# Spacing instructions between the GpSimd feature gathers, with a small scratch tile, a shared semaphore and a re-sized SBUF arena

A Trainium2 kernel in raw Bass, reviewed for correctness before it was run.

## The reference

~~~python
import numpy as np
import jax
import jax.numpy as jnp
def _softmax(x, axis=-1):
    return jax.nn.softmax(x, axis=axis)
def _gelu(x):
    return jax.nn.gelu(x, approximate=True)
def _silu(x):
    return jax.nn.silu(x)
def _sigmoid(x):
    return jax.nn.sigmoid(x)
def _layernorm(x, axis=-1, eps=1e-05):
    m = jnp.mean(x, axis=axis, keepdims=True)
    v = jnp.var(x, axis=axis, keepdims=True)
    return (x - m) / jnp.sqrt(v + eps)
def _scatter_add(tgt, idx, src, axis=0):
    return tgt.at[idx].add(src)
def _segment_sum(src, seg, n):
    return jax.ops.segment_sum(src, seg, n)
kernel_name = 'mk_gnn_resnorm_d2_gnn_r16_fe69d6'
def setup_inputs(seed: int=0):
    np.random.seed(seed)
    _w = jnp.asarray
    def _rec_inputs():
        import jax
        import jax.numpy as jnp
        _gk = jax.random.key(seed)
        x = -0.0004402 + 1 * jax.random.normal(jax.random.fold_in(_gk, 1), (6250, 16), jnp.float32)
        src = jax.random.randint(jax.random.fold_in(_gk, 2), (200000,), 0, 6250, jnp.int32)
        dst = jax.random.randint(jax.random.fold_in(_gk, 3), (200000,), 0, 6250, jnp.int32)
        _o = jnp.argsort(dst, stable=True)
        src = src[_o]
        dst = dst[_o]
        edge_attr_16 = -3.57403e-05 + 0.999761 * jax.random.normal(jax.random.fold_in(_gk, 12), (200000, 16), jnp.float32)
        return (x, src, dst, edge_attr_16)
    x, src, dst, edge_attr_16 = _rec_inputs()
    def _L0_gnn_setup():
        import jax, jax.numpy as jnp
        import numpy as np
        N_NODES = 1875
        N_EDGES = 18750
        IN_FEATS = 16
        OUT_FEATS = 16
        EDGE_DIM = 16
        key = jax.random.key(seed)
        ks = jax.random.split(key, 8)
        feat = jax.random.normal(ks[0], (N_NODES, IN_FEATS), dtype=jnp.float32)
        efeat = jax.random.normal(ks[1], (N_EDGES, EDGE_DIM), dtype=jnp.float32)
        W_msg = jax.random.normal(ks[2], (EDGE_DIM, IN_FEATS * OUT_FEATS), dtype=jnp.float32) * 0.1
        b_msg = jnp.zeros((IN_FEATS * OUT_FEATS,), dtype=jnp.float32)
        W_attn = jax.random.normal(ks[3], (EDGE_DIM, IN_FEATS * OUT_FEATS), dtype=jnp.float32) * 0.1
        b_attn = jnp.zeros((IN_FEATS * OUT_FEATS,), dtype=jnp.float32)
        src = jax.random.randint(ks[4], (N_EDGES,), 0, N_NODES, dtype=jnp.int32)
        dst = jax.random.randint(ks[5], (N_EDGES,), 0, N_NODES, dtype=jnp.int32)
        return {'feat': feat, 'efeat': efeat, 'W_msg': W_msg, 'b_msg': b_msg, 'W_attn': W_attn, 'b_attn': b_attn, 'src': src, 'dst': dst}
    _L0_gnn_all = _L0_gnn_setup()
    _L0_gnn_in = {k: v for k, v in _L0_gnn_all.items() if k in ('W_msg', 'b_msg', 'W_attn', 'b_attn')}
    del _L0_gnn_all
    def _L1_gnn_setup():
        import jax, jax.numpy as jnp
        import numpy as np
        N_NODES = 6250
        N_EDGES = 200000
        D_FEAT = 16
        key = jax.random.key(seed)
        k1, k2, k3 = jax.random.split(key, 3)
        x = jax.random.normal(k1, (N_NODES, D_FEAT), dtype=jnp.float32)
        edge_index = jax.random.randint(k2, (2, N_EDGES), 0, N_NODES, dtype=jnp.int64)
        edge_attr = jax.random.normal(k3, (N_EDGES, D_FEAT), dtype=jnp.float32)
        return {'x': x, 'edge_index': edge_index, 'edge_attr': edge_attr}
    _L1_gnn_all = _L1_gnn_setup()
    _L1_gnn_in = {k: v for k, v in _L1_gnn_all.items() if k in ()}
    del _L1_gnn_all
    return {'x': x, 'src': src, 'dst': dst, 'edge_attr_16': edge_attr_16, 'L0_gnn_W_msg': _L0_gnn_in['W_msg'], 'L0_gnn_b_msg': _L0_gnn_in['b_msg'], 'L0_gnn_W_attn': _L0_gnn_in['W_attn'], 'L0_gnn_b_attn': _L0_gnn_in['b_attn']}
def reference(x, src, dst, edge_attr_16, L0_gnn_W_msg, L0_gnn_b_msg, L0_gnn_W_attn, L0_gnn_b_attn):
    import jax
    import jax.numpy as jnp
    def _L0_gnn_ref(feat, efeat, W_msg, b_msg, W_attn, b_attn, src, dst):
        import jax, jax.numpy as jnp
        import numpy as np
        N_NODES = 1875
        N_EDGES = 18750
        IN_FEATS = 16
        OUT_FEATS = 16
        EDGE_DIM = 16
        N, in_f = feat.shape
        E = efeat.shape[0]
        w_m = (efeat @ W_msg + b_msg).reshape(E, in_f, -1)
        w_a = (efeat @ W_attn + b_attn).reshape(E, in_f, -1)
        h_src = feat[src][:, :, None]
        e1 = w_m * h_src
        e2 = w_a * h_src
        seg_max = jax.ops.segment_max(e2, dst, num_segments=N)
        ex = jnp.exp(e2 - seg_max[dst])
        denom = jax.ops.segment_sum(ex, dst, num_segments=N)
        attn = ex / denom[dst]
        ft = jax.ops.segment_sum(e1 * attn, dst, num_segments=N)
        return ft.sum(axis=1)
    def _L1_gnn_ref(x, edge_index, edge_attr):
        import jax, jax.numpy as jnp
        import numpy as np
        N_NODES = 6250
        N_EDGES = 200000
        D_FEAT = 16
        nb_node = x.shape[0]
        dst = edge_index[1]
        sums = jax.ops.segment_sum(edge_attr, dst, num_segments=nb_node)
        counts = jax.ops.segment_sum(jnp.ones((edge_attr.shape[0],), dtype=edge_attr.dtype), dst, num_segments=nb_node)
        denom = jnp.where(counts > 0, counts, jnp.ones_like(counts))
        return sums / denom[:, None]
    edge_index = jnp.stack([src, dst])
    x = _layernorm(x + _L0_gnn_ref(x, edge_attr_16, L0_gnn_W_msg, L0_gnn_b_msg, L0_gnn_W_attn, L0_gnn_b_attn, src, dst), axis=-1)
    x = _layernorm(x + _L1_gnn_ref(x, edge_index, edge_attr_16), axis=-1)
    return x
_drawn_inputs = setup_inputs
def setup_inputs(seed=0):
    import zlib
    import numpy as np
    out = dict(_drawn_inputs(seed))
    spreads = {'L0_gnn_b_msg': (0.0, 0.1), 'L0_gnn_b_attn': (0.0, 0.1)}
    factors = {}
    for name, (base, spread) in spreads.items():
        noise = np.random.default_rng([zlib.crc32(name.encode()), seed]).standard_normal(out[name].shape)
        drawn = base * np.exp(spread * noise) if base else spread * noise
        out[name] = jnp.asarray(drawn.astype(out[name].dtype))
    for name, factor in factors.items():
        out[name] = (out[name] * factor).astype(out[name].dtype)
    return out
~~~

## The kernel before

This version passed the check below.

Parts that the change does not touch are left out, as marked.

~~~python
import concourse.bass as bass
from concourse import mybir
from contextlib import ExitStack
import math
N = 6250
E = 200000
L = 8
NC = 49
NP = 128 * NC
EB = 512
NB = 391
EC = 1563
EP = 128 * EC
CH = 32
NQ = 49
NT = 239
NS = NT
ARENA = 47824
RC = 240
NR = 128 * RC
RW = 64
DW = 640
MW = 640
ZROW = NR + RC
K = 100
BIG = -1.0e35
NONE = 100000.0
PADS = -1.0e25
LOW = -3.0e38
WIDE = 880.0
NQE = 4
def plan(upto):
    done, t = [-5, -1], 0
    while len(done) < NQ:
        if upto(t + 1) >= min(CH * (len(done) + 1), EC):
            done.append(t)
        else:
            t += 1
    cover = [max(q for q in range(NQ) if done[q] + 5 <= t) for t in range(RC)]
    return upto, {t: q for q, t in enumerate(done)}, cover
FULL = plan(lambda t: min(EC, 64 + 8 * t))
RCAPS = [56, 45, 43, 41, 40, 40, 39, 38, 38, 37, 37, 36, 36, 35, 35, 35, 34, 34, 34, 33, 33, 33, 32, 32, 32, 32, 31, 31, 31,
         30, 30, 30, 30, 29, 29, 29, 28, 28, 28, 27, 27, 26, 26, 25, 25, 24, 23, 22]
RANKS = [1, 2, 3, 4, 5, 0] + list(range(6, NC - 1))
CAPS = [38] + [RCAPS[x] for x in RANKS]
CAND = 8
RK1 = NC - 1
MAIN = NC - 13
REST = NC - MAIN
FINE = 8
BATCH = [(0, REST - 4), (REST - 4, REST - 2), (REST - 2, REST)]
DEG = [c + c % 2 for c in CAPS]
BINS = 64
LOB, HB = 21, 26
NBT = NB + 5
FAKE = 32 * (NP - N)
HALF = [0] + [12 + math.ceil(5.5 * math.sqrt(32 * c)) for c in range(1, NC + 1)]
WLO = max(h - 32 * c for c, h in enumerate(HALF))
CUTC = [1, CAND + 1, 28, NC + 1]
RUNLO = [WLO + 32 * c - HALF[c] for c in CUTC[0:3]]
RUNHI = [WLO + 32 * (c - 1) + HALF[c - 1] for c in CUTC[1:4]]
PART = [sum(c >= x for x in CUTC[1:3]) for c in range(NC + 1)]
BY_ACT = [c for c in range(1, NC + 1) if c % 5 in (2, 4)]
BY_DVE = [c for c in range(1, NC + 1) if c not in BY_ACT]
def sizes(d):
    return min((s for s in ([8] * e + [6] * f for e in range(9) for f in range(4)) if sum(s) == d), key=len)
GRP, FIRST, LAST = [], [], []
for k in range(NC):
    FIRST.append(len(GRP))
    for a, n in enumerate(sizes(DEG[k])):
        GRP.append((k, sum(sizes(DEG[k])[:a]), n, a))
    LAST.append(len(GRP) - 1)
NGR = len(GRP)
PAIR, FROM = [], []
for g in range(NGR):
    FROM.append(len(PAIR))
    PAIR += [(g, 2 * x) for x in range(GRP[g][2] // 2)]
FROM.append(len(PAIR))
RING = 64
AT, OLD, at, held = [], [], 0, []
for g in range(NGR):
    n = GRP[g][2]
    if at + n > RING:
        at = 0
    over = [h for h, lo, m in held if lo < at + n and at < lo + m]
    held = [(h, lo, m) for h, lo, m in held if h not in over] + [(g, at, n)]
    AT.append(at)
    OLD.append(max(over) if over else None)
    at += n
STEPS, MADE, USED, p, c = [], {}, {}, 0, 0
while c < NGR:
    i = len(STEPS)
    cons = c if MADE.get(LAST[GRP[c][0]], i) < i else None
    spare = cons is not None and p < NGR and i % 12 == 6 and c + 1 < NGR and p > LAST[GRP[c + 1][0]]
    prod = p if not spare and p < NGR and (OLD[p] is None or USED.get(OLD[p], i) <= i - 2) else None
    STEPS.append((prod, cons))
    if prod is not None:
# ... lines 98 to 102 left out
CUTS = [(0, 16), (16, 32), (32, RK1)]
FR = 80
# ... lines 105 to 123 left out
SEGS = [[g] for g in range(LAST[0] + 1)]
# ... lines 125 to 129 left out
HMS = [x + 1 for x, seg in enumerate(SEGS) for g in seg]
FINS = {USED[LAST[k]]: k for k in range(NC)}
NST = len(STEPS) + 4
NORMS = [p for p, c in STEPS].index(FIRST[MAIN + 4] + 2)
ADDS = [c for p, c in STEPS[-8:] if p is None]
def KEPT(n):
    return (n + 1) // 2
def gnn_kernel(nc, xt, dst, src, ea, eat, es, wc, cst, cst2, out):
    f32, bf16, i32 = mybir.dt.float32, mybir.dt.bfloat16, mybir.dt.int32
    ALU, ACT, AX = mybir.AluOpType, mybir.ActivationFunctionType, mybir.AxisListType
    RECD = nc.dram_tensor("rec_d", [EP, RW], i32, kind="Internal").ap()
    RTD = nc.dram_tensor("rt_d", [NR, 4], f32, kind="Internal").ap()
    NIDD = nc.dram_tensor("nid_d", [NR + 2], f32, kind="Internal").ap()
    E0D = nc.dram_tensor("e0_d", [NR], f32, kind="Internal").ap()
    CND = nc.dram_tensor("cn_d", [NR], f32, kind="Internal").ap()
    MKD = nc.dram_tensor("mk_d", [RC, MW], f32, kind="Internal").ap()
    FLD = nc.dram_tensor("fl_d", [2, RC], f32, kind="Internal").ap()
    FLGD = nc.dram_tensor("flg_d", [RC, L * 128], bf16, kind="Internal").ap()
    YD = nc.dram_tensor("y_d", [NP, 32], f32, kind="Internal").ap()
    DTD = nc.dram_tensor("dt_d", [ZROW + 1, DW], f32, kind="Internal").ap()
    ctx = ExitStack()
    with ctx:
        def sb(name, shape, dt=f32):
            return ctx.enter_context(nc.sbuf_tensor(name, shape, dt))
        def sem(name):
            return ctx.enter_context(nc.semaphore(name))
        AR = sb("AR", [128, ARENA])
        def arena(lowest=0):
            used = [lowest]
            def take(shape, dt=f32):
                size = math.prod(shape[1:])
                words = size // 2 if dt == bf16 else size
                lo = used[0]
                used[0] += words + words % 2
                assert used[0] <= ARENA, used[0]
                x = AR[0:shape[0], lo:lo + words]
                x = x if dt == f32 else x.bitcast(dt)
                dims = "abcd"[:len(shape) - 1]
                if len(shape) > 2:
                    x = x.rearrange(f"p ({' '.join(dims)}) -> p {' '.join(dims)}", **dict(zip(dims, shape[1:])))
                return x
            return take
        gen, reg = arena(), arena()
        prep = arena(ARENA - 25496)
        CUM = prep([128, HB, RK1])
        KI = prep([128, RK1], i32)
        OHK = prep([128, RK1, NC])
        RH = prep([128, RK1, 2, NC])
        OHQ = prep([128, RK1, 128])
        ONES = prep([128, 128])
        FB = prep([128, NB])
        JK = prep([128, 512])
        WF = prep([17, 512])
        WD = prep([17, 512])
        FLW = prep([1, 512], bf16)
        WH = prep([17, 3, 512], bf16)
        WSQ = prep([17, 512])
        BK = prep([128, EB])
        WRUN = [prep([128, hi - lo]) for lo, hi in zip(RUNLO, RUNHI)]
        FI, FF = WRUN[1][0:1, 0:NB].bitcast(i32), WRUN[2][0:1, 0:NB]
        JK2 = prep([128, 512])
        JKA = prep([128, 2, 512])
        CS2 = prep([128, 352])
        NB05, SCL, OFS, KKC = (CS2[:, 50 * x:50 * x + 50] for x in range(4))
        WWC, PADM, RPOS = CS2[:, 200:250], CS2[:, 250:299], CS2[:, 300:300 + NC]
        RAW = prep([128, 50])
        RAT = prep([128, 50])
        E5 = prep([128, 1])
        RI = prep([128, 3], i32)
        R0 = prep([128, 1], i32)
        SRC0 = prep([128, CAPS[0]], i32)
        KEY, KT, HOT = (prep([128, CAND]) for _ in range(3))
        KM, EC0 = (prep([128, 1]) for _ in range(2))
        RK = prep([128, RK1])
        WV = prep([1, 4])
        QE = EC // NQE + 1
        XLO = 16 * FR + 17 * max(DEG[0::3])
        XL = arena(XLO)([125, 800])
        chk = arena(XLO + 800)
        EAL = chk([128, 2, 16 * QE])
        SQ = chk([128, 2, 16, QE + 1], bf16)
        NRM = sb("NRM", [128, 8])
        WID = sb("WID", [1, 4])
        SELN = sb("SELN", [128, 1])
        SELD = sb("SELD", [128, 1])
        E0I = sb("E0I", [128, NC], i32)
        CS = sb("CS", [128, 884])
        IDN, TRI, E127 = CS[:, 0:128], CS[:, 128:256], CS[:, 256:257]
        NVAL, RID, IO8 = CS[:, 257:307], CS[:, 307:547], CS[:, 547:555]
        SENT, ONE = CS[0:1, 555:557], CS[0:1, 557:685]
        IOTA, CAPB = CS[:, 692:820], CS[:, 820 + LOB:820 + LOB + HB]
        KO = CS[:, 868:868 + CAND]
        IDB = sb("IDB", [128, 128], bf16)
        BC = sb("BC", [128, 50])
        QF = sb("QF", [128, 50])
        QI = sb("QI", [128, 50], i32)
        EM = gen([128, 3, L * 512])
        BF = RH.rearrange("p c v k -> p (c v k)")[:, 0:4096].rearrange("p (b e) -> p b e", b=8)
        CB = sb("CB", [128, 50])
        SS = sb("SS", [128, 50])
        DG = sb("DG", [128, NC])
        T1 = gen([128, NC])
        TI = gen([128, NC], i32)
        TJ = gen([128, NC], i32)
        NRW = gen([128, NC])
        INC = gen([128, NC])
        OFF = gen([128, 1])
        NV = gen([128, NC, 4])
        TOT = sb("TOT", [1, 1], i32)
        SI = gen([128, NC], i32)
        GI = gen([128, NC], i32)
        G1 = gen([128, NC])
        G2 = gen([128, NC])
        G3 = gen([128, NC])
        GJ = gen([128, NC], i32)
        GK = gen([128, NC], i32)
        ZR = gen([128, RC])
        FLGT = EM[0:120, 0, 0:1024].bitcast(bf16).rearrange("p (h j r) -> p h j r", h=2, j=L)
        M1 = EM[:, 2, 0:960]
        RT = EM[:, 2, 960:1920].rearrange("p (c w) -> p c w", w=4)
        F4 = EM[:, 2, 1920:2880].rearrange("p (w c) -> p w c", w=4)
        F5 = EM[:, 2, 2880:3840].rearrange("p (w c) -> p w c", w=4)
        CX = gen([4, 132])
        CT = gen([4, 128])
        CY = gen([128, 4])
        R1 = gen([128, RC])
        R2 = gen([128, RC])
        R3 = gen([128, RC])
        RE = gen([128, RC])
        RCN = gen([128, RC])
        RN = gen([128, RC])
        TN = gen([120, 2, 130])
        TE = gen([120, 2, 128])
        TC = gen([120, 2, 128])
        MKT = gen([120, 2, MW])
        FLT = gen([120, 2, 2])
        FLG2 = gen([128, 2, 2, RC])
        NID = gen([128, RC])
        E0 = gen([128, RC], i32)
        CNT = gen([128, RC])
        INV = EM[:, 0, 2176:4096].rearrange("p (c j) -> p c j", j=L)
        VAL = gen([128, RC, L])
        FLO = gen([128, RC, L])
        DI = gen([128, DW])
        WS = sb("WS", [K, 512], bf16)
        chunks = [(4096 * q, min(CH, EC - CH * q)) for q in range(NQ)]
        SR = gen([128, EC], i32)
        RB = gen([128, 2, CH, RW])
        REC = gen([128, 4, L * RW])
        HM = gen([128, 2, L * 16])
        LT = sb("LT", [K, 3, L * 128], bf16)
        MA = gen([128, 1024])
        MX = gen([128, 256])
        MF = gen([128, 256])
        MT = gen([128, 2, 256])
        MK = gen([128, 3, MW])
        MC = gen([128, RC, 4])
        U = gen([128, 4, 128])
        UA = gen([128, 128])
        DNS = gen([128, 4, DW])
        EV = gen([128, 3, L * 16])
        GC = 7
        NG = NC // GC
        EMF = EM[:, :, :].rearrange("p b e -> p (b e)")
        DTT = EMF[:, 0:2 * GC * DW].rearrange("p (b c w) -> p b c w", b=2, w=DW)
        RR = EMF[:, 2 * GC * DW:2 * GC * DW + 256 * GC]
        FLR = EMF[0:120, 0:4 * DW].rearrange("p (h k w) -> p h k w", h=2, w=DW)
        FXS = EMF[0:120, 4 * DW:6 * DW].rearrange("p (h w) -> p h w", w=DW)
        QW = 2 * RC
        SCR = [EMF[:, 4096 + QW * i:4096 + QW * i + QW] for i in range(16)]
        RSH = gen([128, 2, RC + 1])
        CSH = gen([128, 3, 2, RC + 1])
        RBF = RB[:, :, :, :].rearrange("p b c w -> p (b c w)")
        LN, TP = RBF[:, 0:256 * GC], RBF[:, 256 * GC:512 * GC]
        VALF = VAL[:, :, :].rearrange("p c j -> p (c j)")
        FT, SA = (VALF[:, 16 * NC * k:16 * NC * k + 16 * NC].rearrange("p (c k) -> p c k", k=16) for k in range(2))
        XN = gen([128, NC, 16])
        Y = gen([128, NC, 16])
        Y2 = gen([128, NC, 16])
        ST = gen([128, 4, NC])
        RCN2 = gen([128, NC])
        HGF = reg([128, 16 * FR])
        xtop = [max(DEG[b::3]) for b in range(3)]
        roff = [0, max(DEG[0::2])]
        xoff = [0, 17 * xtop[0], 17 * (xtop[0] + xtop[1])]
        XE = reg([128, 17 * sum(xtop)], i32)
        RM = reg([128, max(DEG), 16])
        XP = reg([128, roff[1] + max(DEG[1::2]), K], bf16)
        VLD = reg([128, BINS])
        FLR2 = CS[:, 340:340 + 3 * BINS].rearrange("p (x d) -> p x d", d=BINS)
        MXC = reg([128, 2, 28])
        CM = reg([128, 2, NC])
        RRT = reg([128, 256])
        TPT = reg([128, 256])
        DNR = reg([128, 512])
        FT2 = reg([128, 2, 16])
        OUTR = reg([128, NC, 32])
        RCG = reg([128, NC])
        DEGR = reg([128, NC])
        POS = reg([128, NC])
        NODE = reg([128, NC], i32)
        EMR = reg([128, RING * 512])
        PKI, DGI = (EMR[:, 64 * x:64 * x + NC].bitcast(i32) for x in range(2))
        YN = reg([128, NC, 32])
        spare = XP[:, max(DEG[MAIN - 1:]):roff[1], :].rearrange("p j k -> p (j k)").bitcast(f32)
        XNN = spare[:, 0:16 * NC].rearrange("p (c w) -> p c w", w=16)
        STN = spare[:, 16 * NC:19 * NC].rearrange("p (x c) -> p x c", c=NC)
        STI = spare[:, 16 * NC:19 * NC].bitcast(i32).rearrange("p (x c) -> p x c", c=NC)
        STS = spare[:, 19 * NC:19 * NC + 3 * REST].rearrange("p (x c) -> p x c", c=REST)
        SSI = spare[:, 19 * NC:19 * NC + 3 * REST].bitcast(i32).rearrange("p (x c) -> p x c", c=REST)
        YS = CS[:, 128:128 + 16 * REST].rearrange("p (c w) -> p c w", w=16)
        SQS = YN[:, 0:REST, 0:16]
        YB = YN[:, :, 0:16]
        SUF = sb("SUF", [128, HB])
        CNTB = sb("CNTB", [128, HB])
        LASTP = sb("LASTP", [128, HB + 1])
        VIO = sb("VIO", [128, 1])
        RCL = sb("RCL", [128, REST])
        PW = ctx.enter_context(nc.psum_tensor("PW", [128, 4, 512], f32))
        PTB = ctx.enter_context(nc.psum_tensor("PTB", [128, L * 128], bf16))
        PX = ctx.enter_context(nc.psum_tensor("PX", [128, 3, 512], f32))
        PMB = PX[:, 0, :]
        PWF = PW[:, :, :].rearrange("p b x -> p (b x)")
        OH = PWF[:, 512:512 + HB * RK1].rearrange("p (b c) -> p b c", c=RK1)
        DGC, QFR, KF, PK, FE1 = (PWF[:, 1760 + RK1 * x:1760 + RK1 * x + RK1] for x in range(5))
        BASE = PWF[:, 2000:2000 + HB]
        PDN = PX[:, 1:3, :].rearrange("p b e -> p (b e)")
        PDR = PX[:, 2, :]
        PAIRS = [PW[:, 0:2, :], PW[:, 2:4, :]]
        EXP = PX[:, 0:2, :].rearrange("p b e -> p (b e)")
        names = """d_cs d_f d_w d_w2 d_sr d_i0 d_ini d_sc0 d_rl d_s1 d_tl d_mkd d_out d_xn d_fl d_fg d_lr d_fx
            v_hm v_ev v_x1 v_x3 v_tot v_id v_hist v_perm v_tab v_low v_M v_sa v_ln v_p v_pc v_q v_blk v_q0 v_e0 v_c a_c d_b0 d_wr d_c2 v_srch v_rr v_tr v_rb v_w v_gi
            v_mult v_tree v_rmax v_scan v_gm v_sub v_ex v_fx v_e v_var v_fin
            p_f p_o p_x p_y p_t p_T p_W p_mT p_S p_MB p_sum p_lr p_fx p_hist p_perm p_g
            a_w a_T a_exp a_mc a_dn a_z a_u a_r a_m a_ex a_fx
            g_m g_b d_sc d_x a_sq p_sq p_c p_v v_nrm a_x a_p a_out d_y d_yl d_yz v_xm d_xg v_ys d_ou v_ad""".split()
        S = {n: sem(n) for n in names}
        d_xi = [sem(f"d_xi{i}") for i in range(2)]
        d_hg = [sem(f"d_hg{i}") for i in range(2)]
        d_ro = [sem(f"d_ro{i}") for i in range(2)]
        d_bl = [sem(f"d_bl{i}") for i in range(8)]
        d_rec = [sem(f"d_rec{i}") for i in range(4)]
        d_mk = [sem(f"d_mk{i}") for i in range(3)]
        d_lt = [sem(f"d_lt{i}") for i in range(3)]
        d_st = [sem(f"d_st{i}") for i in range(4)]
        d_dt = [sem(f"d_dt{i}") for i in range(2)]
        d_xe = [sem(f"d_xe{i}") for i in range(3)]
        d_ea = [sem(f"d_ea{i}") for i in range(2)]
        d_h0 = [sem(f"d_h0_{a}") for a in range(LAST[0] + 1)]
        d_hl = [sem(f"d_hl{a}") for a in range(LAST[NC - 1] - FIRST[NC - 1] + 1)]
        d_h = [sem(f"d_h{i}") for i in range(4)]
        d_wr = [S["d_wr"], sem("d_wa"), sem("d_wb")]
        d_gr = d_bl + d_rec + d_mk + d_st
        fine = range(FIRST[FINE], FIRST[NC - 1])
        def runs(step, finish):
            for t in range(NT + 1):
                step(t, NT, FULL)
            finish(NT)
        def fork(eng, regular, general):
            over = eng.alloc_register(f"over_{eng.engine.value}")
            eng.wait_ge(S["v_tot"], 1)
            eng.reg_load(over, TOT[0:1, 0:1])
            with eng.If_lt(over, 1):
                regular()
            with eng.Else():
                general()
        def hg_sem(g):
            k, j0, n, a = GRP[g]
            if g in fine:
                return d_gr[g % len(d_gr)]
            return d_h0[a] if k == 0 else d_hl[a] if k == NC - 1 else d_h[k % 4]
        def hg_count(g):
            k, j0, n, a = GRP[g]
            if k in (0, NC - 1):
                return 16 * min(n, CAPS[k] - j0)
            if g in fine:
                return 16 * sum(min(GRP[h][2], CAPS[GRP[h][0]] - GRP[h][1]) for h in fine if h <= g and (g - h) % len(d_gr) == 0)
            return 16 * sum(CAPS[x] for x in range(1, k + 1) if x % 4 == k % 4)
        def em(g, lo=0, hi=None):
            hi = GRP[g][2] if hi is None else hi
            return EMR[:, 512 * (AT[g] + lo):512 * (AT[g] + hi)]
        def feat(g, lo=0, hi=None):
            k, j0, n, a = GRP[g]
            hi = n if hi is None else hi
            return HGF[:, 16 * (FAT[g] + lo):16 * (FAT[g] + hi)]
        def edge(k):
            lo = xoff[k % 3]
            return XE[:, lo:lo + 17 * DEG[k]].bitcast(f32).rearrange("p (j w) -> p j w", w=17)[:, :, 1:17]
        def part(k, lo, hi):
            return XP[:, roff[k % 2]:roff[k % 2] + DEG[k], lo:hi]
        def upper(x):
            return x.bitcast(bf16)[:, :, 1::2]
        def twice(x):
            return x.unsqueeze(2).broadcast_to([128, x.shape[1], 2, 16])
        block = ctx.enter_context(nc.Block())
        @block.sync
        def _(sp):
            sp.dma_start(FI[:, :], dst.rearrange("(b e) -> e b", e=EB)[0:1, 1:1 + NB],
                         allow_slow_non_contiguous=True).then_inc(S["d_f"], 16)
            sp.dma_start(CS[:, :], cst).then_inc(S["d_cs"], 16)
            sp.dma_start(WF[:, :], wc).then_inc(S["d_w"], 16)
            sp.dma_start(XL[:, :], xt[0:N, :].rearrange("(p c) w -> p (c w)", p=125)).then_inc(S["d_x"], 16)
            sp.dma_start(CS2[:, :], cst2).then_inc(S["d_c2"], 16)
            def features(q):
                n = min(QE, EC - QE * q)
                sp.dma_start(EAL[:, q % 2, 0:16 * n], eat[:, 16 * QE * q:16 * QE * q + 16 * n])\
                  .then_inc(d_ea[q % 2], 16)
            sp.wait_ge(S["d_b0"], 32)
            features(0)
            sp.wait_ge(S["g_m"], 9)
            sp.dma_start(YD.rearrange("(p c) w -> p c w", c=NC), OUTR[:, :, :]).then_inc(S["d_yz"], 16)
            sp.wait_ge(S["d_yz"], 16)
            features(1)
            sp.wait_ge(S["a_w"], 2)
            sp.wait_ge(S["v_w"], 2)
            sp.wait_ge(S["g_m"], 2)
            for k, part in enumerate((0, 0, 0, 1, 1, 2)):
                sp.dma_start(WS[16 * k:16 * k + 16, :], WH[0:16, part, :]).then_inc(S["d_w2"], 16)
            for k in range(3):
                sp.dma_start(WS[96 + k:97 + k, :], WH[16:17, k, :]).then_inc(S["d_w2"], 16)
            sp.dma_start(WS[99:100, :], FLW[:, :]).then_inc(S["d_w2"], 16)
            for q in range(2, NQE):
                sp.wait_ge(S["a_sq"], q + 1)
                features(q)
            def regular():
                sp.wait_ge(S["d_y"], 16 * MAIN)
                sp.dma_start(XNN, xt[0:NP, :].rearrange("(p c) k -> p c k", c=NC)).then_inc(S["d_xn"], 16)
                sp.dma_start(YN[:, :, :], YD.rearrange("(p c) w -> p c w", c=NC)).then_inc(S["d_yl"], 16)
                sp.wait_ge(S["v_ln"], 1)
                for p0, p1 in ((0, 112), (112, 127)):
                    sp.dma_start(out[p0 * NC:p1 * NC, :].rearrange("(p c) k -> p c k", c=NC), XNN[p0:p1, :, :])\
                      .then_inc(S["d_out"], 16)
# ... lines 462 to 504 left out
                        sp.wait_ge(S["p_W"], 4 * (t - 3) + 4)
                    sp.dma_start(LT[99:100, t % 3, :], FLGD[t:t + 1, :]).then_inc(d_lt[t % 3], 16)
                    sp.wait_ge(S["a_T"], t + 1)
                    sp.dma_start(LT[48:80, t % 3, :], LT[0:32, t % 3, :]).then_inc(d_lt[t % 3], 16)
                    sp.dma_start(LT[80:96, t % 3, :], LT[0:16, t % 3, :]).then_inc(d_lt[t % 3], 16)
                mask(0)
                mask(1)
                copies(0)
                copies(1)
                def masks(t, nt, pace):
                    if t + 2 < nt:
                        mask(t + 2)
                        copies(t + 2)
                    if t - 1 in pace[1] and t >= 1:
                        record(pace[1][t - 1])
                    if t - 3 in pace[1] and pace[1][t - 3] + 2 < NQ and t >= 2:
                        load(pace[1][t - 3] + 2)
                    if t == 4:
                        sp.wait_ge(S["v_tr"], 12)
                        for h in range(2):
                            for k in range(2):
                                sp.dma_start(FLD[k, 120 * h:120 * h + 120].unsqueeze(1), FLT[:, h, k:k + 1])\
                                  .then_inc(S["d_fl"], 16)
                    if t == 6:
                        sp.wait_ge(S["d_fl"], 64)
                        for h in range(2):
                            for k in range(2):
                                sp.dma_start(FLG2[:, k, h, :], FLD[k:k + 1, :].broadcast_to([128, RC])).then_inc(S["d_fg"], 16)
                    if t == 8:
                        sp.dma_start(tiles[:, NS:RC, :], DI[:, :].unsqueeze(1).broadcast_to([128, RC - NS, DW])).then_inc(S["d_ini"], 16)
                    if t == 24:
                        sp.wait_ge(S["d_ini"], 32)
                    if t >= 4:
                        store(t - 4)
                def stored(nt):
                    for u in range(nt - 3, nt):
                        store(u)
                    for b in range(4):
                        sp.wait_ge(d_st[b], 16 * len(range(b, nt, 4)))
                runs(masks, stored)
                ends = DTD[0:NR, :].rearrange("(h t r) w -> t h r w", h=2, r=128)
                for h in range(2):
                    for k in range(2):
                        sp.dma_start(FLR[:, h, k, :], ends[:, h, 127 * k, :]).then_inc(S["d_lr"], 16)
                sp.wait_ge(S["a_fx"], 1)
                sp.dma_start(DTD[NR:NR + RC, :].rearrange("(h t) w -> t h w", h=2), FXS[:, :, :]).then_inc(S["d_fx"], 16)
                sp.wait_ge(S["v_fin"], 1)
                sp.dma_start(out[0:127 * NC, :].rearrange("(p c) k -> p c k", c=NC), Y2[0:127, :, :]).then_inc(S["d_out"], 16)
                sp.dma_start(out[127 * NC:N, :].unsqueeze(0), Y2[127:128, 0:N - 127 * NC, :]).then_inc(S["d_out"], 16)
                sp.wait_ge(S["d_out"], 32)
            fork(sp, regular, general)
        @block.gpsimd
        def _(g):
            g.memset(FLW[:, :], 0.0).then_inc(S["g_m"], 1)
            g.wait_ge(S["g_m"], 1)
            flv = FLW[:, :].rearrange("p (i a o) -> p i a o", a=2, o=16)
            g.memset(flv[:, :, 0, :], PADS).then_inc(S["g_m"], 1)
            g.memset(ONES[:, :], 1.0).then_inc(S["g_m"], 1)
            g.memset(LASTP[:, 0:1], 0.0).then_inc(S["g_m"], 1)
            g.wait_ge(S["g_m"], 4)
            g.memset(LT[96:99, :, :], 1.0).then_inc(S["g_m"], 1)
            g.wait_ge(S["g_m"], 5)
            g.memset(HGF[:, :], 0.0).then_inc(S["g_m"], 1)
            g.memset(NRM[:, :], 0.0).then_inc(S["g_m"], 1)
            g.memset(RAW[:, :], 0.0).then_inc(S["g_m"], 1)
            g.memset(OUTR[:, :, :], 0.0).then_inc(S["g_m"], 1)
            dv = dst.rearrange("(b e) -> b e", e=EB)
            g.wait_ge(S["v_q0"], 1)
            g.indirect_dma_start(BK[:, :], None, dv, bass.IndirectOffsetOnAxis(ap=QI[:, 0:1], axis=0)).then_inc(S["d_b0"], 16)
            g.wait_ge(S["v_e0"], 1)
            def run_of(x):
                g.indirect_dma_start(WRUN[x][:, :], None, dst.unsqueeze(1), bass.IndirectOffsetOnAxis(ap=RI[:, x:x + 1], axis=0))\
                 .then_inc(d_wr[x], 16)
            run_of(0)
            run_of(1)
            g.wait_ge(S["v_e0"], 2)
            g.indirect_dma_start(SRC0[:, :], None, src.unsqueeze(1), bass.IndirectOffsetOnAxis(ap=R0[:, 0:1], axis=0)).then_inc(S["d_b0"], 16)
            run_of(2)
            g.wait_ge(S["g_m"], 6)
            def gather(k, h):
                j0, n = GRP[h][1:3]
                for j in range(j0, min(j0 + n, CAPS[k])):
                    at = xoff[k % 3] + 17 * j
                    node = SRC0[:, j:j + 1] if k == 0 else XE[:, at:at + 1]
                    if k >= 1 and FREE.get((k, j)) is not None:
                        g.wait_ge(S["v_mult"], FREE[k, j])
                    g.indirect_dma_start(feat(h, j - j0, j - j0 + 1), None, xt,
                                         bass.IndirectOffsetOnAxis(ap=node, axis=0)).then_inc(hg_sem(h), 16)
            def edges_of(k, start):
                lo = xoff[k % 3]
                g.indirect_dma_start(XE[:, lo:lo + 17 * DEG[k]], None, es,
                                     bass.IndirectOffsetOnAxis(ap=start, axis=0)).then_inc(d_xe[k % 3], 16)
            g.wait_ge(S["d_b0"], 32)
            gather(0, 0)
            edges_of(0, R0[:, 0:1])
            for h in range(1, LAST[0] + 1):
                gather(0, h)
            g.wait_ge(S["v_tab"], 1)
            edges_of(1, E0I[:, 1:2])
            g.wait_ge(d_xe[1], 16)
            gather(1, FIRST[1])
            def regular():
                def runs_of(k):
                    if k >= 3:
                        g.wait_ge(S["v_x1"], k - 2)
                        g.wait_ge(S["v_sa"], k - 2)
                        g.wait_ge(S["a_p"], 4 * (k - 3) + 3)
                        for h in range(FIRST[k - 3], LAST[k - 3] + 1):
                            g.wait_ge(hg_sem(h), hg_count(h))
                    edges_of(k, E0I[:, k:k + 1])
                def feats(k):
                    g.wait_ge(d_xe[k % 3], 16 * (k // 3 + 1))
                    for h in range(FIRST[k] + (k == 1), LAST[k] + 1):
                        if h == FIRST[k] + 1 and k + 1 < NC:
                            runs_of(k + 1)
                        gather(k, h)
                g.wait_ge(S["d_yz"], 16)
                def results(k):
                    g.wait_ge(S["a_out"], k + 1)
                    g.wait_ge(S["v_sa"], k + 1)
                    g.indirect_dma_start(YD, bass.IndirectOffsetOnAxis(ap=NODE[:, k:k + 1], axis=0), OUTR[:, k, :], None)\
                     .then_inc(S["d_y"], 16)
                for k in range(1, NC):
                    feats(k)
                    if 5 <= k < MAIN + 5:
                        results(k - 5)
                for k in range(MAIN, NC):
                    g.indirect_dma_start(YS[:, k - MAIN, :], None, xt, bass.IndirectOffsetOnAxis(ap=NODE[:, k:k + 1], axis=0))\
                     .then_inc(S["d_xg"], 16)
                done = [0]
                def then(i):
                    done[0] += 1
                    i.then_inc(S["g_b"], 1)
                    g.wait_ge(S["g_b"], done[0])
                def norm(lo, hi):
                    y, q = YS[:, lo:hi, :], SQS[:, lo:hi, :]
                    s0, s1, s2 = STS[:, 0, lo:hi], STS[:, 1, lo:hi], STS[:, 2, lo:hi]
                    def row_sums(z):
                        then(g.tensor_tensor(q[:, :, 0:8], z[:, :, 0:8], z[:, :, 8:16], ALU.add))
                        then(g.tensor_tensor(q[:, :, 0:4], q[:, :, 0:4], q[:, :, 4:8], ALU.add))
                        then(g.tensor_tensor(q[:, :, 0:2], q[:, :, 0:2], q[:, :, 2:4], ALU.add))
                        then(g.tensor_tensor(s0, q[:, :, 0], q[:, :, 1], ALU.add))
                    row_sums(y)
                    then(g.tensor_scalar(s0, s0, -1.0 / 16, None, ALU.mult))
                    then(g.tensor_tensor(y, y, s0.unsqueeze(2).broadcast_to([128, hi - lo, 16]), ALU.add))
                    then(g.tensor_tensor(q, y, y, ALU.mult))
                    row_sums(q)
                    then(g.tensor_scalar(s1, s0, 1.0 / 16, 1.0e-5, ALU.mult, ALU.add))
                    then(g.tensor_scalar(SSI[:, 2, lo:hi], SSI[:, 1, lo:hi], -0.5, 1597463007.0, ALU.mult, ALU.add))
                    for _ in range(3):
                        then(g.tensor_tensor(s0, s2, s2, ALU.mult))
                        then(g.tensor_tensor(s0, s0, s1, ALU.mult))
                        then(g.tensor_scalar(s0, s0, -0.5, 1.5, ALU.mult, ALU.add))
                        then(g.tensor_tensor(s2, s0, s2, ALU.mult))
                    then(g.tensor_tensor(y, y, s2.unsqueeze(2).broadcast_to([128, hi - lo, 16]), ALU.mult))
                g.wait_ge(S["d_xg"], 16 * REST)
                g.wait_ge(S["v_sa"], NC)
                g.wait_ge(S["v_ln"], 1)
                means = OUTR[:, MAIN:NC - 2, 16:32]
                then(g.tensor_tensor(means, means, RCL[:, 0:REST - 2].unsqueeze(2).broadcast_to([128, REST - 2, 16]), ALU.mult))
                for b, (lo, hi) in enumerate(BATCH):
                    if hi < REST:
                        g.wait_ge(S["a_out"], MAIN + hi)
                        then(g.tensor_tensor(YS[:, lo:hi, :], YS[:, lo:hi, :], OUTR[:, MAIN + lo:MAIN + hi, 0:16], ALU.add))
                        norm(lo, hi)
                        then(g.tensor_tensor(YS[:, lo:hi, :], YS[:, lo:hi, :], means[:, lo:hi, :], ALU.add))
                        norm(lo, hi)
                    else:
# ... lines 673 to 678 left out
            def general():
# ... lines 680 to 751 left out
                for c in range(NC):
# ... lines 753 to 756 left out
                    g.indirect_dma_start(DTT[:, q % 2, c % GC, :], None, DTD,
                                         bass.IndirectOffsetOnAxis(ap=GI[:, c:c + 1], axis=0)).then_inc(d_dt[q % 2], 16)
            fork(g, regular, general)
        @block.scalar
        def _(a):
# ... lines 762 to 862 left out
            def general():
# ... lines 864 to 920 left out
                for g in range(NG):
                    a.wait_ge(d_dt[g % 2], 16 * GC * (g // 2 + 1))
                    d = DTT[:, g % 2, :, 0:512].rearrange("p c (a i o) -> p c a i o", a=2, o=16)
                    if g >= 1:
# ... lines 925 to 1133 left out
        def _(v):
            chain = [0]
            lk = ctx.enter_context(nc.semaphore("v_link"))
# ... lines 1137 to 1172 left out
            M = CAND + 1
# ... lines 1174 to 1475 left out
            def general():
# ... lines 1477 to 1711 left out
                for g in range(NG):
                    d = DTT[:, g % 2, :, 0:512].rearrange("p c (a i o) -> p c a i o", a=2, o=16)
                    r4, t4 = (x.rearrange("p (c i o) -> p c i o", i=16, o=16) for x in (RR, TP))
                    v.wait_ge(d_dt[g % 2], 16 * GC * (g // 2 + 1))
                    v.tensor_reduce(SA[:, GC * g:GC * g + GC, :],
                                    DTT[:, g % 2, :, 512:DW].rearrange("p c (j k) -> p c k j", k=16), AX.X, ALU.add)\
# ... lines 1718 to 1751 left out
def kernel(**inputs):
# ... lines 1753 to 1795 left out
    for name, a in (("xt", xt), ("dst", dstp), ("src", srcp), ("ea", eap), ("eat", eat), ("es", es), ("wc", wc), ("cst", cst), ("cst2", cst2)):
        a = np.ascontiguousarray(a)
        arrays[f"in_{name}"] = a
        args.append(nc.dram_tensor(f"in_{name}", a.shape, mybir.dt.from_np(a.dtype), kind="ExternalInput").ap())
    o = nc.dram_tensor("out_0", (N, 16), mybir.dt.float32, kind="ExternalOutput").ap()
# ... lines 1801 to 1804 left out
~~~

## The change

After every feature-row gather from block 2 on, the GpSimd queue runs a tiny memset into a scratch tile, so that consecutive software-generated gathers are spaced by a short engine instruction. Each memset waits for the one before it. The counting semaphore is one that only the general branch used, so no new semaphore is needed. The 16 words per partition for the scratch tile come out of the shared arena.

~~~diff
--- before.py
+++ after.py
@@ -14,9 +14,9 @@
 CH = 32
 NQ = 49
 NT = 239
 NS = NT
-ARENA = 47824
+ARENA = 47808
 RC = 240
 NR = 128 * RC
 RW = 64
 DW = 640
@@ -219,8 +219,9 @@
         SENT, ONE = CS[0:1, 555:557], CS[0:1, 557:685]
         IOTA, CAPB = CS[:, 692:820], CS[:, 820 + LOB:820 + LOB + HB]
         KO = CS[:, 868:868 + CAND]
         IDB = sb("IDB", [128, 128], bf16)
+        IDLE = sb("IDLE", [128, 16])
         BC = sb("BC", [128, 50])
         QF = sb("QF", [128, 50])
         QI = sb("QI", [128, 50], i32)
         EM = gen([128, 3, L * 512])
@@ -378,8 +379,9 @@
         d_h0 = [sem(f"d_h0_{a}") for a in range(LAST[0] + 1)]
         d_hl = [sem(f"d_hl{a}") for a in range(LAST[NC - 1] - FIRST[NC - 1] + 1)]
         d_h = [sem(f"d_h{i}") for i in range(4)]
         d_wr = [S["d_wr"], sem("d_wa"), sem("d_wb")]
+        g_rest = d_dt[0]
         d_gr = d_bl + d_rec + d_mk + d_st
         fine = range(FIRST[FINE], FIRST[NC - 1])
         def runs(step, finish):
             for t in range(NT + 1):
@@ -580,8 +582,9 @@
             g.wait_ge(S["v_e0"], 2)
             g.indirect_dma_start(SRC0[:, :], None, src.unsqueeze(1), bass.IndirectOffsetOnAxis(ap=R0[:, 0:1], axis=0)).then_inc(S["d_b0"], 16)
             run_of(2)
             g.wait_ge(S["g_m"], 6)
+            rests = [0]
             def gather(k, h):
                 j0, n = GRP[h][1:3]
                 for j in range(j0, min(j0 + n, CAPS[k])):
                     at = xoff[k % 3] + 17 * j
@@ -589,8 +592,13 @@
                     if k >= 1 and FREE.get((k, j)) is not None:
                         g.wait_ge(S["v_mult"], FREE[k, j])
                     g.indirect_dma_start(feat(h, j - j0, j - j0 + 1), None, xt,
                                          bass.IndirectOffsetOnAxis(ap=node, axis=0)).then_inc(hg_sem(h), 16)
+                    if k >= 2:
+                        if rests[0]:
+                            g.wait_ge(g_rest, rests[0])
+                        g.memset(IDLE[:, :], 0.0).then_inc(g_rest, 1)
+                        rests[0] += 1
             def edges_of(k, start):
                 lo = xoff[k % 3]
                 g.indirect_dma_start(XE[:, lo:lo + 17 * DEG[k]], None, es,
                                      bass.IndirectOffsetOnAxis(ap=start, axis=0)).then_inc(d_xe[k % 3], 16)
~~~

## The check

The check is the build for the chip, then a run in the instruction-level simulator with its race detector on. The run must end, and the outputs must be finite and agree with the reference within bounds. The ways it can end:

A. it passes
B. a data race: two accesses to the same memory (SBUF, PSUM or DRAM) that nothing orders, a PSUM bank conflict among them
C. a semaphore race: a wait that different increments can meet, or an increment or clear that is not ordered with a wait and can change what the wait sees
D. deadlock or hang: instructions wait on each other for ever, whether the build finds the cycle, the simulator stops, or the run times out
E. NaN or inf turns up in an output or on the way
F. wrong values: finite, but they differ from the reference by more than the check allows
G. a read of memory that was never written or still holds another tile's data, or an access out of bounds
H. the build refuses the kernel: no space, an operand or instruction that the hardware rules do not allow, or a check of the builder such as low-precision accumulation
I. the chip stops the program with an error

## The review, before the run

**The reused semaphore (least trusted).** `g_rest = d_dt[0]` gives a DMA semaphore a second life.
- The shown uses of `d_dt` are the `DTT` gathers and the ScalarE and VectorE waits `16 * GC * (g // 2 + 1)`. All of them are inside the `general()` functions.
- The new increments sit under `if k >= 2:`. The calls before `fork` are `gather(0, ...)` and `gather(1, FIRST[1])`, so none fires before the branch. Every call with k >= 2 comes from `feats`, inside `regular()`.
- All engines branch on the same `TOT`. In one run the semaphore therefore carries either memset increments of 1 or DMA increments of 16, never both, and the general branch finds it at 0.
- The kernel already shares semaphores across the branches: `d_gr` reuses `d_bl`, `d_rec`, `d_mk` and `d_st`.
- What is new is that one name has both engine and DMA increments in the program text. A builder check against that is the only residual doubt.

**Counts.** The memset total is the sum of `CAPS[2..48]`, which is 1569 − 45 = 1524.
- The first memset has no wait. Memset n+1 waits for n, when exactly n increments have been issued, all by the same engine.
- No other increment can meet a wait, and no wait asks for a value not yet issued. The value 1524 is modest: three 16-increments per step over 80 steps already take `d_lt` to 3840.
- `rests` is a Python counter advanced only while `regular()` is traced, so tracing `general()` afterwards does not disturb it.

**IDLE.** Only these memsets write it and nothing reads it. `g.wait_ge(g_rest, rests[0])` orders each write after the one before. It is its own `sb` allocation, not an arena view.

**Deadlock.** The only new wait is Pool on its own earlier memset, which depends on nothing else. The waits on `v_mult`, `d_xe` and `hg_sem` are unchanged.

**SBUF space.** The arena shrinks by 64 bytes per partition and IDLE takes 64. Both arena sizes are multiples of 64 bytes, so the total stays neutral under rounding.

**Arena ends against 47808.**
- `reg`: EMR covers 12800–45568 and YN ends at 47136, so it fits.
- `gen` ends at 44248.
- `prep` takes 23018 words from its start.
- The assertion in `take` holds for all of them.

**The moved prep area.** `prep = arena(ARENA - 25496)` now starts at 22312 instead of 22328, so every preparation tensor slides down 16 words. That could create a new overlap with something live.
- Below it, XLO = 1280 + 17·56 = 2232 and `chk` starts at 3032. EAL takes 12512 and SQ 6272, ending at 21816. That leaves 496 words clear of 22312.
- Above it, prep ends at 45330, before YN.
- Inside it, prep overlaps the EMR ring, whose slots are 512 words from 12800. A prep tensor reaching one more slot could meet an earlier ring write. Relative to the ring, starts are now CUM 9512, KI 10760, OHK 10808, RH 13160, OHQ 17864, ONES 24008, FB 24136 and JK 24528.
- The later starts run on to CS2 at 31952 and RAW at 32304. No boundary crosses a multiple of 512 when moved by 16. CUM, the closest, ends at 10760, just above 10752, and ended at 10776 before, so it touches slot 21 both times.
- Each tensor therefore overlaps the same ring slots as before, and the existing ordering still covers them.
- The new start stays even, so alignment is kept.

**Data path.** Gather destinations, offsets and `hg_sem` increments are untouched, so `hg_count` still matches. A gpsimd memset of fp32 `[128, 16]` in SBUF is legal and does not touch PSUM. No numerics change and no new read appears. The cost is mostly Pool time.

**Scope and time.** `g_rest` is defined after `d_dt`, and `rests` before `gather`. About 1500 short memsets and waits lengthen the Pool stream but should not time it out.

Chances: A 0.90, B 0.02, C 0.02, D 0.01, E 0.005, F 0.01, G 0.005, H 0.025, I 0.005.
Forecast: A

## The result

The version passed the check. It also gave the right result on a Trainium2 chip.

## An earlier try

An earlier version of this change failed with a data race:

~~~text
RaceCondition: Single-core race (core 0)
WRITE(IDLE) without proper synchronization with prior op WRITE(IDLE) which is Pool instruction #20, but this WRITE is only synchronized with Pool instructions through #12.
Prior Instruction I-2790 :  PL Memset out=[dt.float32@IDLE_set:[[16, 128], [1, 16]]] mode=Const constant=0 
Current Instruction I-2794 :  PL Memset out=[dt.float32@IDLE_set:[[16, 128], [1, 16]]] mode=Const constant=0 
~~~

From that version to this one:

~~~diff
--- before.py
+++ after.py
@@ -374,18 +374,19 @@
         d_lt = [sem(f"d_lt{i}") for i in range(3)]
         d_st = [sem(f"d_st{i}") for i in range(4)]
         d_dt = [sem(f"d_dt{i}") for i in range(2)]
         d_xe = [sem(f"d_xe{i}") for i in range(3)]
         d_ea = [sem(f"d_ea{i}") for i in range(2)]
         d_h0 = [sem(f"d_h0_{a}") for a in range(LAST[0] + 1)]
         d_hl = [sem(f"d_hl{a}") for a in range(LAST[NC - 1] - FIRST[NC - 1] + 1)]
         d_h = [sem(f"d_h{i}") for i in range(4)]
         d_wr = [S["d_wr"], sem("d_wa"), sem("d_wb")]
+        g_rest = d_dt[0]
         d_gr = d_bl + d_rec + d_mk + d_st
         fine = range(FIRST[FINE], FIRST[NC - 1])
         def runs(step, finish):
             for t in range(NT + 1):
                 step(t, NT, FULL)
             finish(NT)
         def fork(eng, regular, general):
             over = eng.alloc_register(f"over_{eng.engine.value}")
             eng.wait_ge(S["v_tot"], 1)
@@ -576,28 +577,33 @@
             def run_of(x):
                 g.indirect_dma_start(WRUN[x][:, :], None, dst.unsqueeze(1), bass.IndirectOffsetOnAxis(ap=RI[:, x:x + 1], axis=0))\
                  .then_inc(d_wr[x], 16)
             run_of(0)
             run_of(1)
             g.wait_ge(S["v_e0"], 2)
             g.indirect_dma_start(SRC0[:, :], None, src.unsqueeze(1), bass.IndirectOffsetOnAxis(ap=R0[:, 0:1], axis=0)).then_inc(S["d_b0"], 16)
             run_of(2)
             g.wait_ge(S["g_m"], 6)
+            rests = [0]
             def gather(k, h):
                 j0, n = GRP[h][1:3]
                 for j in range(j0, min(j0 + n, CAPS[k])):
                     at = xoff[k % 3] + 17 * j
                     node = SRC0[:, j:j + 1] if k == 0 else XE[:, at:at + 1]
                     if k >= 1 and FREE.get((k, j)) is not None:
                         g.wait_ge(S["v_mult"], FREE[k, j])
                     g.indirect_dma_start(feat(h, j - j0, j - j0 + 1), None, xt,
                                          bass.IndirectOffsetOnAxis(ap=node, axis=0)).then_inc(hg_sem(h), 16)
-                    g.memset(IDLE[:, :], 0.0)
+                    if k >= 2:
+                        if rests[0]:
+                            g.wait_ge(g_rest, rests[0])
+                        g.memset(IDLE[:, :], 0.0).then_inc(g_rest, 1)
+                        rests[0] += 1
             def edges_of(k, start):
                 lo = xoff[k % 3]
                 g.indirect_dma_start(XE[:, lo:lo + 17 * DEG[k]], None, es,
                                      bass.IndirectOffsetOnAxis(ap=start, axis=0)).then_inc(d_xe[k % 3], 16)
             g.wait_ge(S["d_b0"], 32)
             gather(0, 0)
             edges_of(0, R0[:, 0:1])
             for h in range(1, LAST[0] + 1):
                 gather(0, h)
~~~

## Which parts matter

Each of these was run through the same check:

- the change without its part at lines 18 to 18 (from `ARENA = 47824`) of the kernel before: passed the check
- the change without its part at lines 593 to 593 (from `def edges_of(k, start):`) of the kernel before: passed the check

## Why

**Writes to `IDLE`.** This is the place that broke before. The earlier try had a bare `g.memset(IDLE[:, :], 0.0)` after every gather. The race detector refused it: a write to `IDLE` followed Pool instruction #20, also a write to `IDLE`, but was "only synchronized with Pool instructions through #12". Both were memsets on the Pool queue, so program order alone did not count.

In this version each memset carries `.then_inc(g_rest, 1)`, and the next one follows `g.wait_ge(g_rest, rests[0])`. `rests[0]` is the number of memsets already issued, so the wait passes only when all of them have completed. No other instruction shown touches `IDLE`, so this chain orders every pair. A wait one lower would leave the last memset unordered with the next (not run).

**The borrowed semaphore.** `g_rest = d_dt[0]` is safe because of `if k >= 2:`.
- `gather(0, ...)` and `gather(1, FIRST[1])` run before `fork`, and there the guard skips the memset.
- The shown uses of `d_dt`, the gathers into `DTT` and the waits `16 * GC * (g // 2 + 1)`, are inside `general()`.
- All engines that reach `fork` read the same `TOT`, so in one run the semaphore carries only one kind of increment.

Dropping the guard would be a small slip. Block 0 has 38 gathers and the first group of block 1 has 8, so 46 increments would come before the branch. The general branch would then not find the semaphore at 0 at its first gather into `DTT`, as it must be there (not run).

**Counts.** Blocks 2 to 48 have 1524 gathers, so there are 1524 memsets. No wait asks for a value not yet issued on the same queue, so the chain cannot deadlock on itself.

**The moved arena.** `prep = arena(ARENA - 25496)` slides 16 words down.
- `chk` ends at word 21816 and `prep` now starts at 22312.
- `YN` ends at 47136, below 47808.

The run with the memset part left out kept the smaller arena and passed, so the shift alone passes the check in the branch that run took. The run with `ARENA = 47824` kept also passed. The shrink was therefore not needed to make room: the 64 extra bytes per partition fit without it.

**Values.** The memsets feed nothing. The run without them passed, so no result that the check compared depends on the spacing.

**What is not settled.** No output shown says which branch the passing run took. The new memsets exist only in `regular()`, so their order there rests on the code, on the contrast with the earlier try, and on `regular()` having been taken. The earlier try's memset was not guarded by `k`, so its report may come from before `fork`. Nothing shown says whether the spacing helps the time.

## On a chip

This version did give the right result on a Trainium2 chip, so the result itself is not left open for the run made there. The simulator pass does not show whether the short memsets space the software-generated gathers in a useful way, and no timing is shown. A run of the general branch on a chip is not shown either; this rests on the result as reported and on the code.

## The review in hindsight

The review was right. The deciding step is its line on the scratch tile: "`g.wait_ge(g_rest, rests[0])` orders each write after the one before." The earlier try had neither this wait nor the guard on `k`, and its report names the missing order between two writes to `IDLE`.

The review passed over that point quickly. It did not say that two memsets on one queue would be a race without the wait, and it put the least trust in the borrowed semaphore. Its check of that semaphore was sound: `if k >= 2:` together with the calls before `fork` closed it. The doubt about a builder check on mixed increments was settled when the build passed.

Some smaller points remain. Its count of the SBUF total as neutral was right, but it did not ask whether the shrink was needed; a run without the shrink passed. It also stated that "No boundary crosses a multiple of 512" after listing starts only up to `JK` and then `CS2` and `RAW`, so the bounds between the `WRUN` tensors were claimed without numbers. Worked out, those tensors now start at 28112, 28480 and 29336 relative to the ring, which bears the claim out. It compared the insides of `prep` with the ring of the regular branch, not with the `gen` tensors that share the same words, and the run that kept the shift and left out the memsets covers the branch it took.

## What to carry to other kernels

When a dummy instruction writes a scratch tile again and again, give each write a semaphore increment and make the next write wait for it: the race detector does not accept program order on the Pool queue. The Trainium skill's GPSIMD Engine Reference likewise says that consecutive Pool instructions are not a barrier between the engine's cores. When a semaphore is borrowed from another branch, check that no new increment can fire before the branch.
